# A change to a kernel

A Trainium2 kernel in raw Bass. Each change is traced through the code before it is run; then its result is given, and at the end why.

## The inputs

The reference program's inputs, by name, type and shape:

~~~text
x: float32 [2, 512, 1024]
ctx_4096: float32 [2, 1024, 1024]
L0_attn_Wqkv: float32 [1024, 768]
L0_attn_bqkv: float32 [768]
L0_attn_Wo: float32 [256, 1024]
L0_attn_bo: float32 [1024]
L0_xattn_x1_scale: float32 [1]
L0_xattn_x1_zp: float32 [1]
L0_xattn_x2_scale: float32 [1]
L0_xattn_x2_zp: float32 [1]
L0_ffn_c1_w: float32 [16, 1024]
L0_ffn_c2_w: float32 [3584, 16]
L0_ffn_w1: float32 [3584, 1024]
L0_ffn_w2t: float32 [3584, 1024]
~~~

## The kernel

This version passes the check below. Parts that the changes do not touch are left out, as marked.

~~~python
from contextlib import ExitStack
import concourse.bass as bass
from concourse import mybir
P = 128
F32 = mybir.dt.float32
F32R = mybir.dt.float32r
BF16 = mybir.dt.bfloat16
ALU = mybir.AluOpType
ACT = mybir.ActivationFunctionType
AX = mybir.AxisListType
KB = 1024
BANK = 512
# ... lines 13 to 67 left out
def decoder_layer(nc, x_in, xT_in, ctx_in, wqkv, wT_in, bqk, bv, wo, bo, s1, z1, s2, z2, c1, c2, w1, w2, out):
# ... lines 69 to 163 left out
    id_f = small("id_f", [P, P], F32)
    id_b = small("id_b", [P, P], BF16)
# ... lines 166 to 193 left out
    with ExitStack() as ctx:
# ... lines 195 to 220 left out
        id_b_ready = sem("id_b_ready")
# ... lines 222 to 448 left out
                sp.wait_ge(unit_done, g * NU + NU)
                for j in range(GJ):
                    load_w2(g + 1, j)
                if masks:
                    turn_mask(g + 1, 2)
                    turn_mask(g + 1, 3)
            for g in range(PLAIN - 1):
                next_group(g, False, masks=False)
            with sp.Fori(PLAIN - 1, NG - 2) as g:
                next_group(g, False)
            next_group(NG - 2, True)
            for p in range(1, NU - 2, 2):
                t = tile_order(NG - 1)[p // 2]
                sp.wait_ge(unit_added, (NG - 1) * NU + p + 1)
                sp.dma_start(out[t], x[:, t, :]).then_inc(stored, 16)
            t = tile_order(NG - 1)[NT - 1]
            for n, c in ((NU - 1, slice(0, BANK)), (NU + 1, slice(BANK + GH, D))):
                sp.wait_ge(unit_added, (NG - 1) * NU + n)
                sp.dma_start(out[t][:, c], x[:, t, c]).then_inc(stored, 16)
            sp.wait_ge(stored, 16 * (NT + 2))
        @block.gpsimd
        def _(pool):
            nc.gpsimd.memset(id_f[:, :], 0.0).then_inc(ident_zeroed, 1)
            pool.wait_ge(ident_zeroed, 1)
            nc.gpsimd.affine_select(out=id_f[:, :], in_=id_f[:, :], compare_op=ALU.not_equal, fill=1.0,
                                    base=0, pattern=[[-1, P]], channel_multiplier=1).then_inc(ident_ready, 1)
            for c in range(VALUE_CHUNK + 2):
                if c == 0:
                    pool.wait_ge(W_hi0_done, 1)
                else:
                    pool.wait_ge(W_hi_done, c)
                nc.gpsimd.tensor_tensor(w_part(W_lo, c), w_part(W_raw, c), w_part(W_hi, c).bitcast(F32),
                                        ALU.subtract).then_inc(W_lo_done, 1)
            def lo_xT1(*chunks):
                for c in chunks:
                    k = x1_chunk(c)
                    pool.wait_ge(xT1_hi_done, c + 1)
                    nc.gpsimd.tensor_tensor(xT_lo[1][:, k, :], xT_raw[1][:, k, :], xT_hi[1][:, k, :].bitcast(F32),
                                            ALU.subtract).then_inc(xT1_lo_done, 1)
            lo_xT1(0)
            pool.wait_ge(bo_loaded, 16)
            def add_bo(*tiles):
                for t in tiles:
                    pool.wait_ge(mv_done, t + 1)
                    nc.gpsimd.tensor_tensor(x[:, t, :], x[:, t, :], bo_b[:, :], ALU.add).then_inc(bo_added, 1)
            lo_xT1(1)
            add_bo(0)
            lo_xT1(2, 3)
            add_bo(1, 2, 3, 4)
            def add_q2(b, i):
                if i == 1:
                    if b == 0:
                        pool.wait_ge(bo_added, NT)
                    else:
                        pool.wait_ge(Wo_lo_done, 1)
                else:
                    pool.wait_ge(summing, b * (KD - 2) + i - 1)
                pool.wait_ge(q2_done, b * KD + i + 1)
                add = q2_sum[b][:, :].bitcast(F32) if i > 1 else q2[b][:, 0, :]
                nc.gpsimd.tensor_tensor(q2_sum[b][:, :], add, q2[b][:, i, :],
                                        ALU.add).then_inc(q2_summed if i == KD - 1 else summing, 1)
            def cut_Wo():
                pool.wait_ge(Wo_hi_done, 1)
                nc.gpsimd.tensor_tensor(Wo_lo[:, :, :], Wo_raw[:, :, :], Wo_hi[:, :, :].bitcast(F32),
                                        ALU.subtract).then_inc(Wo_lo_done, 1)
            def convert_ctx(*tiles):
                for i in tiles:
                    if i >= KD:
                        pool.wait_ge(mm_done, nth("Q", 1, 1 if i < KD + 4 else 3) + 1)
                    pool.wait_ge(ctx_rounded, i + 1)
                    nc.gpsimd.tensor_scalar(q2[i // KD][:, i % KD, :], ctx_slot[i % 4], -(ROUND + CENTRE), 1.0,
                                            ALU.add, ALU.mult).then_inc(q2_done, 1)
            convert_ctx(0, 1)
            add_bo(5)
            convert_ctx(2, 3)
            add_bo(6)
            convert_ctx(4, 5)
            add_bo(7)
            convert_ctx(6, 7)
            add_q2(0, 1)
# ... lines 529 to 538 stand in the diff
            pool.wait_ge(c1_hi_done, 1)
            odd = c1_cut[:, :, :, :].rearrange("p k (a s) r -> p k a s r", s=2)[:, :, :, 1, :]
            nc.gpsimd.tensor_tensor(odd, c1_wide.to_broadcast([P, KD, SLOTS // 2, RANK]), odd.bitcast(F32),
                                    ALU.subtract).then_inc(c1_done, 1)
            for i in range(1, KD):
                add_q2(1, i)
            def add_corr(t):
                pool.wait_ge(normed, t + 1)
                pool.wait_ge(bank_free, nth("CB", t // TB, 1) + 1)
                nc.gpsimd.tensor_tensor(x[:, t, :], x[:, t, :], corr[:, t // TB, :], ALU.add).then_inc(corr_added, 1)
            def norm3(t):
                pool.wait_ge(rstd_ready, nth_chain(2, t) + 1)
                if t >= 4:
                    pool.wait_ge(mm_done, nth("T3", t - 4, 1) + 1)
                nc.gpsimd.tensor_scalar(xn3[t % 4][:, :], x[:, t, :], rstd[:, t:t + 1], nmr[:, t:t + 1], ALU.mult,
                                        ALU.add).then_inc(normed3, 1)
            def lo_A(g, i, raw, hi, lo):
                pool.wait_ge(A_hi_done, cuts_before(g) + (i + 1))
                nc.gpsimd.tensor_tensor(lo[:, :, :], raw[:, :, :], hi[:, :, :].bitcast(F32), ALU.subtract).then_inc(A_lo_done, 1)
            def lo_w2(g, j):
                pool.wait_ge(w2_hi_done, g * GJ + (j + 1))
                nc.gpsimd.tensor_tensor(w2_lo[:, j, :], w2_raw[:, j, :], w2_hi[:, j, :].bitcast(F32), ALU.subtract).then_inc(w2_lo_done, 1)
            def plain_lo(g, i):
                lo_A(g, i, raws[i], (slot0, slot1, slot2, cut_tmp)[i], (lo_A11, lo_r12, lo_r21, lo_r22)[i])
            steps = [0]
            def T_step(dst, a, b, op, half):
                k = slice(2 * half, 2 * half + 2)
                a, b = (v[:, k, :].bitcast(F32) for v in (a, b))
                nc.gpsimd.tensor_tensor(dst[:, k, :], a, b, op).then_inc(T_summing, 1)
                steps[0] += 1
                pool.wait_ge(T_summing, steps[0])
            def sum_T1(half):
                T_step(T_raw[1], B12[0], B11[0], ALU.subtract, half)
                T_step(T_raw[1], T_raw[1], B12[1], ALU.add, half)
                T_step(T_raw[1], T_raw[1], B11[1], ALU.subtract, half)
            def sum_T2(half):
                T_step(T_raw[2], B22[0], T_raw[1], ALU.subtract, half)
                T_step(T_raw[2], T_raw[2], B22[1], ALU.add, half)
            def sum_T4(half):
                T_step(T_raw[4], B21[0], T_raw[2], ALU.subtract, half)
                T_step(T_raw[4], T_raw[4], B21[1], ALU.add, half)
            def sum_T3(half):
                T_step(T3_part, B22[0], B12[0], ALU.subtract, half)
                T_step(T3_part, T3_part, B22[1], ALU.add, half)
                T_step(T_raw[3], T3_part, B12[1], ALU.subtract, half)
            def lo_T(n, half):
                pool.wait_ge(T_hi_done, 2 * (1, 2, 4, 3).index(n) + half + 1)
                k = slice(2 * half, 2 * half + 2)
                nc.gpsimd.tensor_tensor(T_lo[n][:, k, :], T_raw[n][:, k, :], T_hi[n][:, k, :].bitcast(F32),
                                        ALU.subtract).then_inc(T_lo_done, 1)
            plain_lo(0, 0)
            for t in range(NT):
                add_corr(t)
            nc.gpsimd.iota(order[:, :], pattern=[[-1, BLK]], base=BLK, channel_multiplier=0,
                           allow_small_or_imprecise_dtypes=True).then_inc(order_counted, 1)
            pool.wait_ge(order_counted, 1)
            nc.gpsimd.tensor_scalar(order[:, :], order[:, :], PICK_STEP, 0.0, ALU.mult, ALU.add).then_inc(order_ready, 1)
            for t in range(6):
                norm3(t)
            for i in range(1, 4):
                plain_lo(0, i)
            for t in range(6, NT):
                norm3(t)
            lo_w2(0, 0)
            lo_w2(0, 1)
            pool.wait_ge(bank_free, NJ)
            pool.wait_ge(mm_done, nth("XA", NT - 1, 1) + 1)
            sum_T1(0)
            sum_T1(1)
            pool.wait_ge(u1_done, 1)
            sum_T2(0)
            sum_T2(1)
            for i in range(4):
                plain_lo(1, i)
            sum_T4(0)
            sum_T4(1)
            lo_T(1, 0)
            lo_T(1, 1)
            lo_w2(1, 0)
            lo_w2(1, 1)
# ... lines 619 to 658 left out
        def _(act):
# ... lines 660 to 717 left out
            def hi_Q(b, c):
                act.wait_ge(q_scaled, 4 * b + c + 1)
                if b == 0 and c == 0:
                    act.wait_ge(bias_loaded, 32)
                dst = (q_hi if c < DC else k_hi)[b]
                nc.scalar.activation(dst[:, c % DC, :], job_bank("Q", b, c)[:, :], ACT.Identity,
                                     bias=bqk_s[:, c:c + 1], scale=1.0).then_inc(hi_done, 1)
            def hi_V(b, i):
                act.wait_ge(vbias_added, 2 * b + i + 1)
                if (b, i) == (1, 0):
                    act.wait_ge(W_lo_done, VALUE_CHUNK + 2)
                nc.scalar.activation(v_hi[b][:, 2 * i:2 * i + 2, :],
                                     job_bank("V", b, i)[:, :].rearrange("p (t d) -> p t d", t=2),
                                     ACT.Copy).then_inc(hi_done, 1)
# ... lines 732 to 748 left out
            def scale_ctx(i):
                act.wait_ge(ctx_loaded[i % 4], 16 * (i // 4 + 1))
                nc.scalar.activation(ctx_slot[i % 4], ctx_slot[i % 4], ACT.Relu, bias=qp[:, 3:4],
                                     scale=inv2).then_inc(ctx_scaled, 1)
            def centre_q1(t):
                act.wait_ge(q1_rounded, t + 1)
                if t == 0:
                    act.wait_ge(uncentre_ready, 1)
                if t == 3:
                    act.wait_ge(c1_done, 1)
                if t >= 4:
                    act.wait_ge(q1T_loaded[t % 4], 16 * (t // 4))
                nc.scalar.activation(q1[:, t % 4, :], xn[:, t % 2, :], ACT.Identity, bias=uncentre, scale=1.0,
                                     accum_out=q1_sum[:, t:t + 1]).then_inc(q1_done, 1)
            def hi_A(g, i, src, slot):
                nc.scalar.activation(slot[:, :, :], src[:, :, :], ACT.Copy).then_inc(A_hi_done, 1)
            def plain_hi(g, i):
                if i == 0:
                    if g == 0:
                        act.wait_ge(mm_done, nth("O", 1, 1) + 1)
                    else:
                        act.wait_ge(hid_done, 4 * g)
                act.wait_ge(r_loaded[i], 16 * g + 16)
                hi_A(g, i, raws[i], (slot0, slot1, slot2, cut_tmp)[i])
            def hi_w2(g, j):
                act.wait_ge(w2_loaded[j], g * 16 + 16)
                if isinstance(g, int) and g == 0:
                    act.wait_ge(mm_done, nth("XA", NT - 1, 1) + 1)
                nc.scalar.activation(w2_hi[:, j, :], w2_raw[:, j, :], ACT.Copy).then_inc(w2_hi_done, 1)
            def hi_T_sum(n, half):
                act.wait_ge(T_summing, {1: 3, 2: 8, 4: 12, 3: 17}[n] + {1: 3, 2: 2, 4: 2, 3: 3}[n] * half)
                k = slice(2 * half, 2 * half + 2)
                nc.scalar.activation(T_hi[n][:, k, :], T_raw[n][:, k, :], ACT.Copy).then_inc(T_hi_done, 1)
            def copy_p1(g):
                act.wait_ge(prod_done, fast(g, PRODS, 0))
                nc.scalar.activation(p1, bank[0][:, :], ACT.Copy).then_inc(p1_copied, 1)
            def hi_u(b):
                if b == 0:
                    act.wait_ge(mm_done, nth("U", 0) + 1)
                else:
                    act.wait_ge(u1_done, 1)
                nc.scalar.activation(u_stack[:, b * SB:(b + 1) * SB], u_bank[b][:, :], ACT.Copy).then_inc(u_hi_done, 1)
            def hi_h(g, r, b):
                if isinstance(g, int) and g < PLAIN:
                    act.wait_ge(hid_done, 4 * g + c_order(g).index((r, b)) + 1)
                else:
                    act.wait_ge(sum_done, summed(g, f"c{r + 1}{b + 1}"))
                    if (r, b) == (1, 1):
                        act.wait_ge(masked, fast(g, MASKED, 1))
                nc.scalar.activation(h_hi[:, r, b * SB:(b + 1) * SB], bank[c_bank(g, r, b)][:, :],
                                     ACT.Relu).then_inc(h_hi_done, 1)
            def both(f, *a):
                f(*a, 0)
                f(*a, 1)
            act.dma_start(w_part(W_raw, 0), w_part(wqkv, 0)).then_inc(W_loaded[0], 16)
            act.wait_ge(eps_ready, 1)
            nc.scalar.activation(eps_root, eps, ACT.Sqrt).then_inc(root_table, 1)
            for c in range(VALUE_CHUNK):
                hi_xT0(c)
                if c > 0:
                    hi_W(c)
            hi_W(VALUE_CHUNK)
            hi_W(VALUE_CHUNK + 1)
            roots(0, 0)
            sum_W(0, 1)
            copy_rows(0)
            hi_xT1(0)
            copy_w_rows(0)
            hi_xT1(1)
            for c in range(4):
                hi_Q(0, c)
            copy_w_rows(1)
            hi_xT1(2)
            hi_xT1(3)
            hi_V(0, 0)
            hi_V(0, 1)
            act.wait_ge(qp_ready, 1)
            scale_ctx(0)
            scale_ctx(1)
            roots(0, 4)
            for i in range(TB):
                exp(0, i)
# ... lines 831 to 856 stand in the diff
            nc.scalar.activation(eps_root, eps, ACT.Sqrt)
            act.wait_ge(c1_loaded, 16)
            nc.scalar.activation(c1_cut[:, :, :, :], c1_wide.to_broadcast([P, KD, SLOTS, RANK]),
                                 ACT.Copy).then_inc(c1_hi_done, 1)
            variance(1, 0)
            variance(1, 1)
            hi_O(1, 0)
            roots(1, 0)
            hi_O(1, 1)
            norm(1, 0)
            norm(1, 1)
            centre_q1(0)
            variance(1, 2)
            centre_q1(1)
            variance(1, 3)
            roots(1, 2)
            plain_hi(0, 0)
            variance(1, 4)
            norm(1, 2)
            norm(1, 3)
            variance(1, 5)
            roots(1, 4)
            centre_q1(2)
            centre_q1(3)
            variance(1, 6)
            norm(1, 4)
            norm(1, 5)
            variance(2, 0)
            variance(1, 7)
            roots(1, 6)
            centre_q1(4)
            norm(1, 6)
            centre_q1(5)
            variance(2, 1)
            roots(2, 0)
            norm(1, 7)
            centre_q1(6)
            centre_q1(7)
            variance(2, 2)
            variance(2, 3)
            roots(2, 2)
            variance(2, 4)
            variance(2, 5)
            roots(2, 4)
            both(hi_T, 0)
            both(hi_T, 1)
            plain_hi(0, 1)
            plain_hi(0, 2)
            variance(2, 6)
            both(hi_T, 2)
            both(hi_T, 3)
            both(hi_T, 4)
            both(hi_T, 5)
            variance(2, 7)
            roots(2, 6)
            plain_hi(0, 3)
            hi_u(0)
            both(hi_T, 6)
            both(hi_T, 7)
            hi_w2(0, 0)
            hi_w2(0, 1)
            hi_u(1)
            hi_h(0, *FIRST_ORDER[0])
            hi_h(0, *FIRST_ORDER[1])
            act.wait_ge(c2_loaded, 2 * 16 * SLOTS)
            act.wait_ge(score_done, PAIRS)
            nc.scalar.activation(c2_stack[:, :], c2_raw[:, :], ACT.Copy).then_inc(c2_hi_done, 1)
            hi_h(0, *FIRST_ORDER[2])
            hi_h(0, *FIRST_ORDER[3])
            for i in range(4):
                plain_hi(1, i)
            both(hi_T_sum, 1)
            both(hi_T_sum, 2)
            both(hi_T_sum, 4)
            hi_w2(1, 0)
            hi_w2(1, 1)
            for c in PLAIN_ORDER:
                hi_h(1, *c)
            both(hi_T_sum, 3)
            with act.Fori(PLAIN, NG) as g:
# ... lines 937 to 963 left out
        def _(dve):
# ... lines 965 to 1089 left out
            def round_ctx(i):
                r = ctx_slot[i % 4]
                dve.wait_ge(ctx_scaled, i + 1)
                nc.vector.tensor_scalar(r, r, QMAX, ROUND, ALU.min, ALU.add).then_inc(ctx_rounded, 1)
# ... lines 1094 to 1177 left out
                dve.wait_ge(hid_done, g * 4 + 3)
                dve.wait_ge(masked, fast(g, MASKED, 1))
                add_sum(bank[2][:, :], 2, u4_masked)
            def make_c22(g):
                dve.wait_ge(sum_done, summed(g, "v22"))
                for n in (2, 3):
                    dve.wait_ge(mask_loaded[n], (g - PLAIN) * 16 + 16)
                nc.vector.tensor_tensor(by_tile(bank[1][:, :]), by_tile(bank[1][:, :]), mask_of(1, 1),
                                        ALU.add).then_inc(sum_done, 1)
            def make_c21(g):
                dve.wait_ge(hid_done, g * 4 + 4)
                dve.wait_ge(masked, fast(g, MASKED, 2))
                add_sum(bank[0][:, :], 0, u7)
            def add_unit(g, p):
                t, n = tile_order(g)[p // 2], p % 2
                c = slice(n * BANK, (n + 1) * BANK)
                dve.wait_ge(unit_done, g * NU + (p + 1))
                if isinstance(g, int) and g == 0:
                    if p == 0:
                        dve.wait_ge(rowbias_ready, 1)
                        dve.wait_ge(normed3, NT)
                    nc.vector.scalar_tensor_tensor(x[:, t, c], bank[unit_banks(g)[p]][:, :], rowbias[:, t:t + 1],
                                                   x[:, t, c], ALU.add, ALU.add).then_inc(unit_added, 1)
                else:
                    nc.vector.tensor_tensor(x[:, t, c], bank[unit_banks(g)[p]][:, :], x[:, t, c],
                                            ALU.add).then_inc(unit_added, 1)
            nc.vector.memset(eps, 4 * EPS).then_inc(eps_ready, 1)
            nc.vector.memset(uncentre, -(ROUND + CENTRE)).then_inc(uncentre_ready, 1)
            def first_stats(*tiles):
                for t in tiles:
                    dve.wait_ge(x_loaded[t], 16)
                    stats_of(t)
            dve.wait_ge(W_loaded[0], 16)
            nc.vector.tensor_copy(w_part(W_hi, 0), w_part(W_raw, 0)).then_inc(W_hi0_done, 1)
            lo_xT0(0)
            lo_xT0(1)
            lo_xT0(2)
            first_stats(0)
            lo_xT0(3)
            first_stats(1)
            lo_xT0(4)
            first_stats(2)
            first_stats(3)
            split_m_cols(0)
            norm_scale(0, 0)
            sum_W(1)
            split_w_cols(slice(0, 4))
            dve.wait_ge(bias_loaded, 32)
            scale_Q(0, 0)
            scale_Q(0, 1)
            lo_Q(0, 0)
            scale_Q(0, 2)
            lo_Q(0, 1)
            scale_Q(0, 3)
            sum_W(2)
            split_w_cols(slice(4, 6))
            lo_Q(0, 2)
            lo_Q(0, 3)
            dve.wait_ge(qp_loaded, 64)
            nc.vector.reciprocal(inv1, qp[:, 0:1])
            nc.vector.reciprocal(inv2, qp[:, 2:3])
            nc.vector.tensor_tensor(s12, qp[:, 0:1], qp[:, 2:3], ALU.mult)
            nc.vector.tensor_scalar(d1, qp[:, 1:2], -1.0, CENTRE, ALU.mult, ALU.add)
            link(nc.vector.tensor_scalar(d2, qp[:, 3:4], -1.0, CENTRE, ALU.mult, ALU.add))
            nc.vector.tensor_tensor(cs, s12, d1, ALU.mult)
            link(nc.vector.tensor_tensor(rb_mul, s12, d2, ALU.mult))
            nc.vector.scalar_tensor_tensor(rb_add, rb_mul, float(D), d1, ALU.mult, ALU.mult).then_inc(qp_ready, 1)
            lo_V(0, 0)
            lo_V(0, 1)
            first_stats(4)
            first_stats(5)
            maxima(0)
            first_stats(6)
            first_stats(7)
            split_m_cols(1)
            norm_scale(0, 4)
            round_ctx(0)
            round_ctx(1)
            inverse_sums(0)
            round_ctx(2)
# ... lines 1258 to 1280 stand in the diff
            add_WO(1)
            lo_O(1, 0)
            norm_scale(1, 0)
            lo_O(1, 1)
            round_q1(0)
            add_WO(2)
            round_q1(1)
            add_WO(3)
            add_WO(4)
            norm_scale(1, 2)
            add_WO(5)
            copy_CB(0)
            round_q1(2)
            add_WO(6)
            round_q1(3)
            add_XA(0)
            norm_scale(1, 4)
            copy_CB(1)
            add_WO(7)
            round_q1(4)
            norm_scale(1, 6)
            add_XA(1)
            round_q1(5)
            round_q1(6)
            add_XA(2)
            round_q1(7)
            add_XA(3)
            add_XA(4)
            norm_scale(2, 0)
            add_XA(5)
            norm_scale(2, 2)
            add_XA(6)
            norm_scale(2, 4)
            lo_T(0)
            lo_T(1)
            add_XA(7)
            lo_T(2)
            lo_T(3)
            lo_T(4)
            lo_T(5)
            norm_scale(2, 6)
            lo_u(0)
            cut_c2(0)
            row_biases()
            dve.wait_ge(order_ready, 1)
            pick_first(0, 0)
            lo_T(6)
            lo_T(7)
            pick_first(0, 1)
            lo_u(1)
            lo_h(0, 0, 0)
            lo_h(0, 1, 0)
            pick_first(0, 2)
            pick_first(0, 3)
            dve.wait_ge(score_done, PAIRS)
            late_c2()
            lo_h(0, 0, 1)
            lo_h(0, 1, 1)
            def unit_sums(g, off=0):
                pick_first(g + 1, 0, off)
                for p in range(4):
                    add_unit(g, p)
                pick_first(g + 1, 1, off)
                for p in range(4, NU):
                    add_unit(g, p)
                pick_first(g + 1, 2, off)
                pick_first(g + 1, 3, off)
            def fast_start(g):
                make_u2(g)
                make_u4(g)
            def fast_rest(g):
                make_c11(g)
                lo_h(g, 0, 0)
                make_u7(g)
                make_v22(g)
                make_c22(g)
                make_c12(g)
                lo_h(g, 1, 1)
                lo_h(g, 0, 1)
                make_c21(g)
# ... lines 1361 to 1389 left out
        def _(pe):
# ... lines 1391 to 1403 left out
            def transpose_norm(t):
                pe.wait_ge(normed3, t + 1)
                for h in range(2):
                    job = ("T3", t, h)
                    take_bank(*job)
                    for k in range(4):
                        c = slice((4 * h + k) * P, (4 * h + k + 1) * P)
                        last = nc.tensor.transpose(job_bank(*job)[:, k * P:(k + 1) * P], xn3[t % 4][:, c], id_f[:, :])
                    last.then_inc(mm_done, 1)
            def spread_rows(b):
# ... lines 1414 to 1418 left out
                for i in range(TB):
                    t, m = TB * b + i, slice(i * P, (i + 1) * P)
                    nc.tensor.transpose(rows_bank[0][:, m], rstd[:, t:t + 1].to_broadcast([P, P]), id_f[:, :])
                for i in range(TB):
                    last = nc.tensor.transpose(rows_bank[1][0:4, i * P:(i + 1) * P], m_cols[:, i, :].bitcast(F32), id_f[:, :])
                last.then_inc(rows_spread, 1)
            def spread_weight_sums(i):
# ... lines 1426 to 1429 left out
                for n in range(2 if i else 4):
                    last = nc.tensor.transpose(home[0:4, n * P:(n + 1) * P], w_cols[:, 4 * i + n, :].bitcast(F32), id_f[:, :])
# ... lines 1432 to 1495 left out
            def transpose_probs(b, i):
                take_bank("PT", b, i)
                pe.wait_ge(exp_done, b * TB + i + 1)
                for k in range(TB):
                    last = nc.tensor.transpose(job_bank("PT", b, i)[:, k * P:(k + 1) * P],
                                               probs[:, i, k * P:(k + 1) * P], id_f[:, :])
# ... lines 1502 to 1585 left out
            def hidden_mask(g, r, b):
                pe.wait_ge(pick_ready, g * PAIRS + (pair_order(g).index(2 * b + 1) + 1))
                for i in range(TB):
                    last = nc.tensor.matmul(bank[c_bank(g, r, b)][:, i * P:(i + 1) * P],
                                            pick[:, TB * b + i, r * P:(r + 1) * P], id_b[:, :], start=False,
                                            stop=i == TB - 1)
                last.then_inc(hid_done, 1)
            def opening_mask(g, r, b):
                for i in range(TB):
                    nc.tensor.matmul(bank[c_bank(g, r, b)][:, i * P:(i + 1) * P],
                                     pick[:, TB * b + i, r * P:(r + 1) * P], id_b[:, :], start=i == 0, stop=False)
# ... lines 1597 to 1679 left out
            for i in range(WARM):
                nc.tensor.transpose(bank[7][:, (i % 4) * P:(i % 4 + 1) * P], id_f[:, :], id_f[:, :])
# ... lines 1682 to 1754 left out
            pe.wait_ge(id_b_ready, 1)
# ... lines 1756 to 1814 left out
~~~

## The check

Each version is built for the chip and then run in the instruction-level simulator with its race detector on. The run must end, and the outputs must be finite and agree with the reference within bounds. A version can fail by a data race, a semaphore race, a deadlock, NaN or inf, wrong values, a read of memory that it has not written, or a refusal by the build. The simulator fills memory that was never written with NaN and refuses most reads of bytes that still belong to an earlier tile.

## Change 1, to the kernel above

~~~diff
--- before.py
+++ after.py
@@ -529,10 +529,9 @@
             convert_ctx(8, 9, 10, 11)
             add_q2(0, 2)
             add_q2(0, 3)
-            convert_ctx(12, 13, 14)
+            cut_Wo()
             add_q2(0, 4)
-            convert_ctx(15)
-            cut_Wo()
+            convert_ctx(12, 13, 14, 15)
             add_q2(0, 5)
             add_q2(0, 6)
             add_q2(0, 7)
@@ -831,26 +830,34 @@
             copy_rows(1)
             scale_ctx(2)
             scale_ctx(3)
+            hi_V(1, 0)
             scale_ctx(4)
+            hi_Q(1, 0)
             scale_ctx(5)
-            hi_V(1, 0)
+            hi_Q(1, 1)
             scale_ctx(6)
-            for c in range(4):
-                hi_Q(1, c)
-                scale_ctx(2 * c + 7)
-                scale_ctx(2 * c + 8)
-            scale_ctx(15)
+            scale_ctx(7)
+            hi_Q(1, 2)
+            scale_ctx(8)
+            scale_ctx(9)
+            hi_Q(1, 3)
+            scale_ctx(10)
             act.wait_ge(mm_done, nth("V", 1, 1) + 1)
             act.dma_start(Wo_raw[:, :, :], wo).then_inc(Wo_loaded, 16)
             hi_V(1, 1)
+            scale_ctx(11)
             for i in range(TB):
                 hi_PT(0, i)
             act.wait_ge(Wo_loaded, 16)
             nc.scalar.activation(Wo_hi[:, :, :], Wo_raw[:, :, :], ACT.Copy).then_inc(Wo_hi_done, 1)
+            scale_ctx(12)
             for i in range(TB):
                 exp(1, i)
+            scale_ctx(13)
             hi_O(0, 0)
+            scale_ctx(14)
             hi_O(0, 1)
+            scale_ctx(15)
             for i in range(TB):
                 hi_PT(1, i)
             act.wait_ge(root_table, 1)
@@ -1258,23 +1265,25 @@
             round_ctx(3)
             lo_V(1, 0)
             round_ctx(4)
-            round_ctx(5)
-            round_ctx(6)
             nc.vector.tensor_copy(id_b[:, :], id_f[:, :]).then_inc(id_b_ready, 1)
             for c in range(4):
                 scale_Q(1, c)
                 lo_Q(1, c)
-                round_ctx(2 * c + 7)
-                round_ctx(2 * c + 8)
+                for i in ((5,), (6, 7), (8, 9), (10,))[c]:
+                    round_ctx(i)
             lo_V(1, 1)
             for i in range(TB):
                 lo_PT(0, i)
-            round_ctx(15)
+            round_ctx(11)
             maxima(1)
+            round_ctx(12)
             inverse_sums(1)
             nc.vector.tensor_scalar(ones_r[:, :], id_f[:, :], 0.0, 1.0, ALU.mult, ALU.add).then_inc(ones_r_ready, 1)
+            round_ctx(13)
             lo_O(0, 0)
             lo_O(0, 1)
+            round_ctx(14)
+            round_ctx(15)
             for i in range(TB):
                 lo_PT(1, i)
             add_WO(0)
~~~

### Trace

**Step 1. The hunks.**
- Hunk 1, Pool. `cut_Wo()` moves ahead of `add_q2(0, 4)`. `convert_ctx(12, 13, 14, 15)` becomes one call after it. Touched: `Wo_raw`, `Wo_hi`, `Wo_lo`, `ctx_slot[0..3]`, `q2[1][:, 4..7]`, `Wo_lo_done`, `q2_done`, `summing`.
- Hunk 2, Activation. `scale_ctx(4..15)` are spread between `hi_V(1, 0)`, `hi_Q(1, 0..3)`, `hi_V(1, 1)`, the PT, exp and O steps. Touched: `ctx_slot`, `ctx_loaded`, `ctx_scaled`. The `hi_*` order itself is V10, Q10 to Q13, V11, PT0, as before.
- Hunk 3, Vector. `round_ctx(5..15)` are spread in a similar way. `lo_*`, `maxima(1)` and `inverse_sums(1)` keep their mutual order. Touched: `ctx_slot`, `ctx_rounded`.
- No allocation, shape or dtype changes.

**Step 2. Are the indices complete and in order?**
`scale_ctx` on Activation runs 2, 3, 4, 5, 6, 7, 8, 9, 10, 11, 12, 13, 14, 15, each once, after 0 and 1. `round_ctx` runs 0, 1, 2, 3, 4, then the tuple `((5,), (6, 7), (8, 9), (10,))[c]` gives 5; 6, 7; 8, 9; 10, then 11, 12, 13, 14, 15. `(5,)` and `(10,)` are real tuples, so the inner `for` works. Pool converts 0 to 15 once each. The counted waits `ctx_scaled >= i + 1`, `ctx_rounded >= i + 1` and `q2_done >= b*KD + i + 1` therefore still name the right producer. Each semaphore has one producing engine here, and the Trainium skill's PSUM page gives the Vector, Scalar and GpSimd queues as strict FIFO.

**Step 3. Can the four-slot ring close a cycle?**
The edges are load i, then `scale_ctx(i)`, `round_ctx(i)` and the conversion of i, which frees the slot for load i+4. The SP lines that issue load i+4 are left out; the natural wait is `q2_done >= i + 1`. Under that reading:
- i = 4: Activation reaches `scale_ctx(4)` after `hi_V(1, 0)`. Vector runs `lo_V(1, 0)` before `round_ctx(4)`, so V10 needs only rounds 0 to 3. Load 4 needs conversion 0, hence `round_ctx(0)`, which is long before.
- i = 5: Vector does `scale_Q(1, 0)` and `lo_Q(1, 0)`. The second depends on `hi_Q(1, 0)`, which sits behind `scale_ctx(4)`, whose load is free. `hi_Q(1, 0)` is ahead of `scale_ctx(5)`, and `round_ctx(5)` follows `lo_Q(1, 0)`.
- c = 1: `hi_Q(1, 1)` sits behind `scale_ctx(5)`. That needs conversion 1, not round 5. Rounds 6 and 7 need loads freed by conversions 2 and 3.
- c = 2: `hi_Q(1, 2)` sits behind scales 6 and 7. Round 8 needs conversion 4, so round 4; round 9 needs round 5. Both precede on Vector.
- c = 3: `hi_Q(1, 3)` sits behind `scale_ctx(9)`, which needs conversion 5. Round 10 needs conversion 6, which Pool does after `add_bo(7)`; round 6 is already issued.

No edge points forward through c = 3.

**Step 4. Does the tail of the ring deadlock?**
`lo_V(1, 1)` depends on `hi_V(1, 1)`, behind `scale_ctx(10)`; load 10 depends on round 6. `scale_ctx(11)` needs conversion 7, hence round 7, done. It comes before `hi_PT(0, *)` and does not need `round_ctx(11)`, so Vector may sit in `lo_PT(0, *)` meanwhile.

`scale_ctx(12)` needs conversion 8. Pool has `pool.wait_ge(bo_added, NT)` in `add_q2(0, 1)`, met by its own eight `add_bo`, then the wait for Q(1, 1). Round 8 is in c = 2. Then `exp(1, *)` may need `maxima(1)`. Vector has only `round_ctx(11)` before it, and `scale_ctx(11)` is earlier on Activation.

`round_ctx(12)` precedes `inverse_sums(1)`, and `scale_ctx(12)` precedes the exps, so neither blocks the other. `round_ctx(13)` precedes `lo_O(0, 0)`; `scale_ctx(13)` precedes `hi_O(0, 0)`. `scale_ctx(14)` and `scale_ctx(15)` need conversions 10 and 11, so rounds 10 and 11, both before `maxima(1)`. `lo_O(0, 1)` depends on `hi_O(0, 1)`, behind scale 14, which needs nothing from rounds 14 or 15. The ring drains.

**Step 5. Does the early `cut_Wo()` block Pool in a cycle?**
It has `pool.wait_ge(Wo_hi_done, 1)`. The increment is on the `Wo_hi` copy, after `hi_PT(0, *)` and before `scale_ctx(12)`. Ahead of that copy Activation needs scales up to 11, so conversions up to 7, all before `cut_Wo()` on Pool. Pool itself needs conversion 11 first, hence round 11, which follows `lo_PT(0, *)`; those need only `hi_PT(0, *)`. Afterwards conversion 12 waits for round 13 by count, reachable as in step 4. Placing `cut_Wo()` before conversion 12 closes no loop.

**Step 6. Does `cut_Wo()` lose an order it used to inherit?**
Before, conversion 12 had waited for Q(1, 3) on Pool ahead of it. Now only conversions 8 to 11 and their Q(1, 1) wait precede. If `Wo_lo` lies over operands of Q(1, 3), is it still ordered? `Wo_hi_done` follows, on Activation, `act.wait_ge(mm_done, nth("V", 1, 1) + 1)` and `hi_Q(1, 3)`, whose `q_scaled` wait follows that job's result. The order survives by that route.

The other side: `Wo_lo_done` used to imply conversions 12 to 15, and now does not. In printed code the waiter is `add_q2(1, 1)`, on Pool after conversion 15, with its own `q2_done` wait. Whether SP or PE reuses `ctx_slot` on the strength of `Wo_lo_done`, or `Wo_lo` overlays the slots, stands in omitted lines. This remains open, without printed evidence of a fault.

**Step 7. The sums.**
`add_q2(0, 4)` waits `summing >= 3` and `q2_done >= 5`; conversion 4 is long past. `add_q2(0, 5..7)` want `q2_done` 6, 7, 8. The sums for b = 1 wait up to 16, after conversion 15. Accumulation order is unchanged, so the values are too.

**Step 8. Does later work lose an order?**
`c1_done` follows `add_q2(0, 7)` on Pool and so conversion 15. That needs round 15 (Vector, before `lo_PT(1, *)`) and scale 15 (Activation, before `hi_PT(1, *)`). `centre_q1(3)` waits for `c1_done`, far later on Activation. `norm` and `variance` come after the whole ring on Activation; their buffers are not printed. PSUM banks are unaffected, since every `hi_*` and `lo_*` keeps its sequence; `scale_ctx` and `round_ctx` work on the slots alone.

**Step 9. Weighing.**
The printed waits give an acyclic order, complete counts and unchanged arithmetic. The riskiest access is the earlier write of `Wo_lo`, ordered by `pool.wait_ge(Wo_hi_done, 1)` and the V(1, 1) wait behind it; the residue is a hidden overlay with the context slots, which would show as a race. The forecast is a pass.

Verdict before the run: it passes the check (chance of passing: 75 in 100).

### Result

The version passed the check. It also gave the right result on a Trainium2 chip.

## Why change 1 passed

A near version deadlocked:

~~~text
DeadlockException: Deadlock detected!
simulate(): machine quiescent with 20 timeline(s) still parked — deadlock:
  core 0 I-1423: parked on SemWait { wait: SyncWait { sync_type: semaphore, id: 185, ant_name: Some("ctx_scaled"), wait_mode: sem_ge_imm, wait_value: Some(6), wait_reg: None }, receive_overhead_ns: 7 }
  core 0 I-220: parked on SemWait { wait: SyncWait { sync_type: semaphore, id: 187, ant_name: Some("q2_done"), wait_mode: sem_ge_imm, wait_value: Some(6), wait_reg: None }, receive_overhead_ns: 0 }
[cut]
~~~

From that version to this one:

~~~diff
--- before.py
+++ after.py
@@ -857,6 +857,6 @@
             hi_O(0, 0)
             scale_ctx(14)
+            hi_O(0, 1)
             scale_ctx(15)
-            hi_O(0, 1)
             for i in range(TB):
                 hi_PT(1, i)
@@ -1267,13 +1267,9 @@
             round_ctx(4)
             nc.vector.tensor_copy(id_b[:, :], id_f[:, :]).then_inc(id_b_ready, 1)
-            round_ctx(5)
             for c in range(4):
                 scale_Q(1, c)
                 lo_Q(1, c)
-                if c == 0:
-                    round_ctx(6)
-                else:
-                    round_ctx(2 * c + 5)
-                    round_ctx(2 * c + 6)
+                for i in ((5,), (6, 7), (8, 9), (10,))[c]:
+                    round_ctx(i)
             lo_V(1, 1)
             for i in range(TB):
~~~

The easiest place to break is the Vector loop around `scale_Q(1, c)`. On Activation, `hi_Q(1, 0)` now stands ahead of `scale_ctx(5)`. It begins with `act.wait_ge(q_scaled, 4 * b + c + 1)`, a wait for 5, which by the names and the count `scale_Q(1, 0)` on Vector supplies (its body is left out).

The near version issues `round_ctx(5)` before that loop. `round_ctx(5)` executes `dve.wait_ge(ctx_scaled, i + 1)`, so it waits for 6. The sixth increment belongs to `scale_ctx(5)`, queued behind `hi_Q(1, 0)`, while `scale_Q(1, 0)` is queued behind `round_ctx(5)`: a cycle of two in-order queues. The message prints the parked wait, `ctx_scaled` with value 6. The other one, `q2_done` with value 6, is likely a downstream waiter for the conversion of context tile 5.

Here `for i in ((5,), (6, 7), (8, 9), (10,))[c]:` places `round_ctx(5)` after `scale_Q(1, 0)` and `lo_Q(1, 0)`. The later entries match too: scales 6 and 7 precede `hi_Q(1, 2)`, scales 8 and 9 precede `hi_Q(1, 3)`, and scale 10 follows it. The kernel before the change could round 5 early because `scale_ctx(5)` stood ahead of `hi_V(1, 0)` and every `hi_Q(1, c)`.

The rule, from the code and the message, is that a queue must not wait for work that stands behind a wait for its own later instruction. The strict FIFO queues come from the Trainium skill's PSUM page.

The trace in hindsight. The forecast was right. Step 3 decided it: `hi_Q(1, 0)` is ahead of `scale_ctx(5)`, and `round_ctx(5)` follows `lo_Q(1, 0)`. The near version reverses exactly that Vector order. 

Step 3 rested on an assumed SP wait for reloading a slot. Step 6 left the overlays of `Wo_lo` and the context slots open, and step 8 the buffers of `norm` and `variance`. The clean simulator run with its race detector settles these for this version in the check, and the chip run gave the right result.

To carry over. When per-tile steps are interleaved anew on two in-order engines, check for each moved wait that its producer is not queued behind a wait for something the waiting engine issues later. Here `round_ctx(5)` had to follow `scale_Q(1, 0)` once `scale_ctx(5)` followed `hi_Q(1, 0)`.
